# A change to a kernel

A Trainium2 kernel in raw Bass. Each change is traced through the code before it is run; then its result is given, and at the end why.

## The kernel

This version passes the check below. Parts that the changes do not touch are left out, as marked.

~~~python
import concourse.bass as bass
from concourse import mybir
F32 = mybir.dt.float32
BF16 = mybir.dt.bfloat16
F32R = mybir.dt.float32r
U32 = mybir.dt.uint32
ALU = mybir.AluOpType
ACT = mybir.ActivationFunctionType
AX = mybir.AxisListType.X
P = 128
C = 256
CT = C // P
NB, T = 4, 256
TOK = NB * T
TT = TOK // P
HALF = 512
NH = TOK // HALF
# ... lines 18 to 23 left out
def half(h):
    return slice(h * HALF, (h + 1) * HALF)
# ... lines 26 to 31 left out
        self.sem, self.n = nc.alloc_semaphore(name), 0
# ... lines 33 to 35 left out
class Signal:
    def __init__(self, sem, base=0):
        self.sem, self.base, self.total = sem, base, base
    def up(self, n=1):
        self.total += n
        return self.sem
    def at(self, n):
        return self.sem, self.base + n
# ... lines 44 to 46 left out
        self.base = (nc.sbuf_base + 63) // 64 * 64
        self.signals, self.spare, self.kept = {}, [], set()
        self.v_steps, self.a_steps = Steps(nc, "vector_steps"), Steps(nc, "scalar_steps")
        self.fences = nc.alloc_semaphore("stage_fence")
        self.pairs = [nc.alloc_psum_tensor(f"bank{i}", [P, 2, 512], F32) for i in range(4)]
        self.banks = [self.pairs[i // 2][:, i % 2, :] for i in range(8)]
        b = self.buf
        self.XT, self.XC = b("residual", [P, CT, TOK]), b("conditioned", [P, CT, TOK])
        self.ident, self.identb = b("ident", [P, P]), b("identb", [P, P], BF16)
# ... lines 56 to 83 left out
    def at(self, base):
        self.base = base
# ... lines 86 to 98 left out
        at = self.d["vec_offsets"][name] + n
# ... lines 100 to 106 left out
def arrive(k, e):
    e.drain().then_inc(k.fences, 1)
def leave(k, e, n):
    e.wait_ge(k.fences, 4 * n)
def mm(e, out, pairs, start=True, stop=True):
    last = None
    for n, (lhs, rhs) in enumerate(pairs):
        last = e.matmul(out, lhs, rhs, start=start and n == 0, stop=stop and n == len(pairs) - 1, skip_group_check=True)
    return last
# ... lines 116 to 118 left out
def wkv_vector(k, e, jobs, finish=1):
    for at, (l, ct) in enumerate(jobs):
# ... lines 121 to 126 left out
        for b in range(NB):
            dec = k.decay[:, l, ct, b:b + 1]
            now, later = slice(b * T, (b + 1) * T), slice(b * T + 1, (b + 1) * T)
            for x, before, behind in ((k.ekv, k.nf, nb), (k.ek, k.df, db)):
                xs = x[:, ct, now]
                e.tensor_tensor_scan(before[:, later], xs[:, 0:T - 1], dec.to_broadcast([P, T - 1]), 0.0, ALU.add, ALU.mult).then_inc(k.v_steps.sem, 1)
                k.v_tick()
                yield
                e.tensor_tensor_scan(behind[:, now][:, ::-1], dec.to_broadcast([P, T]), xs[:, ::-1], 0.0, ALU.mult, ALU.add).then_inc(k.v_steps.sem, 1)
# ... lines 136 to 166 left out
    l, ct = job
# ... lines 168 to 183 left out
    for l, ct in jobs:
# ... lines 185 to 220 left out
    for ct in range(CT):
# ... lines 222 to 241 left out
def start_sync(k, e):
# ... lines 243 to 246 left out
    e.dma_start(k.ident[:, :], d["ident"]).then_inc(k["load_ident"].up(16), 16)
# ... lines 248 to 257 left out
        e.tensor_scalar(k.kvg[:, :, now], k.kv[:, :, now], k.gain[:, b:b + 1], None, ALU.mult).then_inc(k["side_gained"].up(), 1)
# ... lines 259 to 261 left out
    e.tensor_tensor(k.ekv[:, :, half(h)], k.ek[:, :, half(h)], k.kvg[:, :, half(h)], ALU.mult).then_inc(k["side_weighted"].up(), 1)
def first_exponent(k, e, q):
    h, ct = q // 2, q % 2
# ... lines 265 to 267 left out
def first_scans(k, e, q, x, before, behind, done):
    h, ct = q // 2, q % 2
    for i in range(2):
        b, o = 2 * h + i, ct * HALF + i * T
        dec, xs = k.decay[:, 0, ct, b:b + 1], x[:, ct, b * T:(b + 1) * T]
        e.tensor_tensor_scan(before[:, o + 1:o + T], xs[:, 0:T - 1], dec.to_broadcast([P, T - 1]), 0.0, ALU.add, ALU.mult).then_inc(done.up(), 1)
        e.tensor_tensor_scan(behind[:, o:o + T][:, ::-1], dec.to_broadcast([P, T]), xs[:, ::-1], 0.0, ALU.mult, ALU.add).then_inc(done.up(), 1)
# ... lines 275 to 280 left out
    h, ct = q // 2, q % 2
# ... lines 282 to 291 left out
    h, ct = q // 2, q % 2
# ... lines 293 to 375 left out
def first_den_tensor(k, e, q):
    ct = q % 2
# ... lines 378 to 381 left out
    mm(e, k.banks[2 + ct][:, :], [(k.ident[:, :], a[:, half(ct)]) for a in (k.df, k.nb[1], k.euk)]).then_inc(k["first_den"].up(), 1)
def first_num_tensor(k, e, q):
    ct = q % 2
# ... lines 385 to 387 left out
    mm(e, k.banks[4 + ct][:, :], [(k.ident[:, :], a[:, half(ct)]) for a in (k.nf, k.nb[0], k.db[0])]).then_inc(k["first_num"].up(), 1)
# ... lines 389 to 436 left out
def linear_spread_vector(k, e, p):
# ... lines 438 to 442 left out
    e.tensor_tensor(m.ql[i][:, :, :], q, m.lamq[:, p % 2, :].unsqueeze(1).to_broadcast([P, 2, P]), ALU.mult).then_inc(k["l0_queries"].up(), 1)
    for j in range(m.BY_VECTOR):
        e.tensor_scalar(m.bdq[i][:, j, :], m.qs[i][:, :], m.heads[:, j:j + 1], None, ALU.mult).then_inc(k["l0_queries"].up(), 1)
def linear_vector(k, e):
    m, banks = k.linear, k.banks
# ... lines 448 to 475 left out
    for n in range(m.UNITS + 1):
# ... lines 477 to 490 left out
        if n < m.UNITS and n % 2 == 0:
# ... lines 492 to 495 left out
            e.tensor_tensor(m.kt[s % 2][:, :].rearrange("p (h d) -> p h d", d=16), banks[1][:, 0:P].rearrange("p (h d) -> p h d", d=16),
                            m.lamr[:, tile(t, 8)].unsqueeze(2).to_broadcast([P, 8, 16]), ALU.mult).then_inc(k["l0_rows_out"].up(), 1)
# ... lines 498 to 521 left out
    for ct in range(CT):
# ... lines 523 to 548 left out
def linear_query_scalar(k, e, p):
# ... lines 550 to 554 left out
    e.copy(m.qs[i][:, :], k.banks[0][:, :]).then_inc(k["l0_q_out"].up(), 1)
# ... lines 556 to 558 left out
def linear_key_scalar(k, e, p):
# ... lines 560 to 563 left out
    e.copy(m.kb[p % 2][:, :], k.banks[0][:, :]).then_inc(k["l0_k_out"].up(), 1)
def linear_values_scalar(k, e, n):
# ... lines 566 to 568 left out
    e.copy(k.linear.values(n), k.banks[7][:, tile(n % 2)].rearrange("p (h d) -> p h d", d=16)).then_inc(k["l0_values_out"].up(), 1)
def linear_scalar(k, e):
    m, banks = k.linear, k.banks
# ... lines 572 to 628 left out
def linear_tensor(k, e):
    m, banks = k.linear, k.banks
# ... lines 631 to 649 left out
    for n in range(m.UNITS + 1):
# ... lines 651 to 661 left out
        if n < m.UNITS and n % 2 == 0:
# ... lines 663 to 667 left out
            e.transpose(banks[1][:, 0:P], m.kb[i][:, tile(u)], k.ident[:, :]).then_inc(k["l0_rows"].up(), 1)
# ... lines 669 to 678 left out
        if n == 9:
            e.wait_ge(*k["l0_state_out"].at(5))
            e.wait_ge(*k["ternary_part"].at(2))
            mm(e, banks[1][:, HALF - 1:HALF], [(k.ones[:, :], m.partp[:, 0:1])]).then_inc(k["ternary_sum"].up(), 1)
# ... lines 683 to 719 left out
    for ct in range(CT):
# ... lines 721 to 728 left out
def rows_tensor(k, e, src, n, done):
    for tt in range(TT):
        last = e.transpose(k.banks[6 + tt // 4][0:n, tile(tt % 4)], src[:, tt, :], k.ident[:, :])
        if tt % 4 == 3:
            last.then_inc(done.up(), 1)
def rows_vector(k, e, n, dst, done):
    for h in range(NH):
        e.wait_ge(*done.at(h + 1))
        e.tensor_copy(dst[0:n, half(h)], k.banks[6 + h][0:n, :]).then_inc(k.v_steps.sem, 1)
        last = k.v_tick()
    return last
def pick_top(k, e, scores, taken, hot, revi, tmp, n, after):
    def bc(a):
        return a.unsqueeze(2).to_broadcast([P, TT, n])
    mx, src = tmp[:, 0, :, 0], scores
    e.wait_ge(k.v_steps.sem, after)
# ... lines 745 to 758 left out
class Top1:
    E, F = 8, 512
    FT = F // P
    BLOCKS = TOK // P + E - 1
    NG, ND, NX = 3, 4, 3
    PARTS = 0, 2, 8, BLOCKS
    def __init__(self, k):
# ... lines 766 to 770 left out
        low = k.base
# ... lines 772 to 789 left out
        self.s = [b(f"m0_s{i}", [P, HALF]) for i in range(4)]
# ... lines 791 to 800 left out
def top1_ahead_sync(k, e):
# ... lines 802 to 805 left out
    e.dma_start(m.sorted.rearrange("(s p) c -> p s c", p=P), m.zero[:, :].unsqueeze(1).to_broadcast([P, m.BLOCKS, C])).then_inc(k["m0_cleared"].up(16), 16)
# ... lines 807 to 823 left out
def top1_places(k, e):
    m, banks, E = k.top1, k.banks, k.top1.E
# ... lines 826 to 830 left out
    def wide(a):
        return a[:, :].unsqueeze(2).to_broadcast([P, E, TT])
# ... lines 833 to 838 left out
    e.tensor_tensor(m.place[:, :, :], m.cum[:, :, :], m.tot[:, :, :], ALU.subtract)
# ... lines 840 to 846 left out
    e.tensor_tensor(m.begin[:, :], m.ends[:, :], m.tiles[:, :], ALU.subtract).then_inc(st, 1)
# ... lines 848 to 857 left out
    e.tensor_tensor(m.beyond[:, :, :], m.slots().unsqueeze(2).to_broadcast([P, m.BLOCKS, E]),
                    m.ends[:, :].unsqueeze(1).to_broadcast([P, m.BLOCKS, E]), ALU.is_ge).then_inc(st, 1)
# ... lines 860 to 869 left out
def top1_shared_add(k, e, part):
    for h in range(NH):
        e.wait_ge(*k["m0_shared_down"].at(4 * part + 3 + h))
        for c in range(CT):
            o = k.XT[:, c, half(h)]
            e.tensor_tensor(o, o, k.banks[c * NH + h][:, :], ALU.add).then_inc(k["m0_shared_added"].up(), 1)
def top1_vector(k, e):
    m, banks = k.top1, k.banks
# ... lines 878 to 885 left out
    e.drain().then_inc(k["m0_hot"].up(), 1)
# ... lines 887 to 903 left out
    for h in range(NH):
# ... lines 905 to 914 left out
def top1_scalar(k, e):
    m, banks = k.top1, k.banks
# ... lines 917 to 926 left out
    def x_out(s):
# ... lines 928 to 930 left out
        e.copy(flat(m.xs[s % 2][:, :, :]), banks[0][:, 0:C]).then_inc(k["m0_xs"].up(), 1)
    x_out(0)
    for s in range(m.BLOCKS + 2):
# ... lines 934 to 941 left out
        if o >= 0:
# ... lines 943 to 946 left out
            e.copy(m.o[i][:, :], banks[6 + o % 2][:, 0:C]).then_inc(k["m0_out"].up(), 1)
        o = s - 1
        if 0 <= o < m.BLOCKS:
# ... lines 950 to 952 left out
            e.copy(flat(m.ht[o % 2][:, :, :]), banks[1][:, :]).then_inc(k["m0_ht"].up(), 1)
# ... lines 954 to 986 left out
def top1_tensor(k, e):
    m, banks, F = k.top1, k.banks, k.top1.F
    e.wait_ge(*k["load_m0_router"].at(32))
    token_logits_tensor(k, e, 1, m.wr, m.E, banks[0], k["m0_logits"])
    for tt in range(TT):
        for c in range(CT):
            last = e.transpose(banks[1 + tt // 2][:, tt % 2 * C + c * P:tt % 2 * C + (c + 1) * P], k.XC[:, c, tile(tt)], k.ident[:, :])
# ... lines 994 to 996 left out
    for bank, w in ((banks[6], m.before()), (banks[7], k.ones[:, :])):
# ... lines 998 to 1000 left out
    def shared(n, last):
# ... lines 1002 to 1011 left out
        if o >= last - 4:
            e.wait_ge(*k["m0_shared_product"].at(o + 1))
            for c in range(CT):
                done = mm(e, banks[c * NH + o % 2][:, :], [(m.sd[:, o // 2, tile(c)], m.s[o % 4][:, :])], start=o % 4 < 2, stop=o % 4 >= 2)
# ... lines 1016 to 1018 left out
    def turn_x(s):
# ... lines 1020 to 1022 left out
        for c in range(CT):
            last = e.transpose(banks[0][:, tile(c)], m.xst[:, s, tile(c)], k.ident[:, :])
# ... lines 1025 to 1028 left out
    for s in range(m.BLOCKS + 2):
# ... lines 1030 to 1048 left out
        if 0 <= o < m.BLOCKS:
# ... lines 1050 to 1052 left out
            for j in range(m.FT):
                last = e.transpose(banks[1][:, tile(j)], m.h[o % 2][:, tile(j)], k.ident[:, :])
# ... lines 1055 to 1060 left out
    for h in range(NH):
        e.wait_ge(*k[f"m0_fetched{h}"].at(16 * TT // 2))
        for c in range(CT):
            for x in range(4):
                last = e.transpose(banks[4 + 2 * h + c][:, tile(x)], m.back[:, 4 * h + x, tile(c)], k.ident[:, :])
            last.then_inc(k["m0_back"].up(), 1)
class Banded:
    NG, Q = 16, 16
    W = T // Q
    KEYS = 2 * Q + Q + NG
    NW = HALF // Q
    GROUPS = 2 * TT
    NS = 3
    def __init__(self, k):
        k.at(k.factor_at[2])
        b = k.buf
        self.xn = b("b_xn", [P, CT, TOK])
# ... lines 1078 to 1080 left out
        self.msk32, self.hot32 = b("b_msk32", [P, 2, HALF]), b("b_hot32", [P, P])
        k.at(k.backward_at)
        self.o4 = b("b_o4", [P, 4, TOK])
# ... lines 1084 to 1086 left out
        self.msk = b("b_msk", [P, 2, HALF], BF16)
# ... lines 1088 to 1090 left out
        self.vw = b("b_vw", [P, TOK // 32, C])
        low = k.base
        self.rs = b("b_rs", [P, TOK])
# ... lines 1094 to 1097 left out
        self.qs = b("b_qs", [P, HALF])
        self.rows = k.nc.dram_tensor("b_values", [NB, 3 * self.Q + T, C], F32).ap()
# ... lines 1100 to 1105 left out
def banded_sync(k, e):
# ... lines 1107 to 1114 left out
    e.dma_start(m.rows[:, 0:first, :].rearrange("b r c -> r b c"), m.zero[:, :].unsqueeze(1).to_broadcast([first, NB, C])).then_inc(k["store_b_zero"].up(16), 16)
    e.wait_ge(*k["b_vg_out"].at(1))
    for i in range(2):
        e.dma_start(m.vw[64 * i + 48:64 * i + 64, :, :], m.vg[:, :].unsqueeze(1).to_broadcast([m.NG, TOK // 32, C])).then_inc(k["load_b_vg"].up(16), 16)
    e.wait_ge(*k["store_b_zero"].at(16))
    for b in range(NB):
        e.wait_ge(*k["b_values_out"].at(2 * b + 2))
        e.dma_start(m.rows[b, first:first + T, :].rearrange("(t p) c -> p t c", p=P), m.values()[:, 2 * b:2 * b + 2, :]).then_inc(k[f"store_b_v{b}"].up(16), 16)
    for b in range(NB):
        e.wait_ge(*k[f"store_b_v{b}"].at(16))
        for i in range(2):
            for j in range(3):
                at, to = 64 * i + m.Q * j, m.vw[64 * i + m.Q * j:64 * i + m.Q * (j + 1), 8 * b:8 * b + 8, :]
                for t in range(2):
                    rows = m.rows[b, P * t + at:P * t + at + 64, :].rearrange("(w r) c -> r w c", r=m.Q)
                    e.dma_start(to[:, 4 * t:4 * t + 4, :], rows).then_inc(k[f"load_b_v{b}"].up(16), 16)
def banded_blocks(k, e, n, queries, done):
# ... lines 1132 to 1135 left out
    src = queries[:, tile(g)].rearrange("p (w q) -> p w q", q=m.Q).unsqueeze(2).to_broadcast([P, 8, 8, m.Q])
    own = m.heads[:, :].unsqueeze(1).unsqueeze(3).to_broadcast([P, 8, 8, m.Q])
# ... lines 1138 to 1144 left out
def banded_vector(k, e):
    m, banks = k.banded, k.banks
# ... lines 1147 to 1149 left out
    def wide(i, o):
        return m.st[:, i, o % 4, :].unsqueeze(2).to_broadcast([P, 8, m.KEYS])
    for h in range(NH):
        e.wait_ge(*k["b_mean"].at(h + 1))
        mean = m.rs[:, half(h)].unsqueeze(1).to_broadcast([P, CT, HALF])
        e.tensor_tensor(m.xn[:, :, half(h)], k.XC[:, :, half(h)], mean, ALU.subtract).then_inc(k["b_centred"].up(), 1)
# ... lines 1156 to 1159 left out
    for i in range(2):
        e.tensor_copy(m.kw[i][:, :, 3 * m.Q:], banks[3][:, tile(i, m.NG)].unsqueeze(1).to_broadcast([P, m.NW, m.NG])).then_inc(k["b_kg_out"].up(), 1)
# ... lines 1162 to 1164 left out
    for n in range(m.GROUPS + 1):
# ... lines 1166 to 1174 left out
        if n < m.GROUPS:
# ... lines 1176 to 1182 left out
            e.tensor_tensor(s, scores, wide(0, n), ALU.subtract).then_inc(k["b_shifted"].up(), 1)
# ... lines 1184 to 1190 left out
def banded_keys(k, e, n, bank):
# ... lines 1192 to 1199 left out
    for i in range(3):
        e.copy(kw[:, :, 2 - i:, tile(i, m.Q)], src[:, :, 0:m.W - 2 + i, :]).then_inc(k["b_keys"].up(), 1)
def banded_queries(k, e, n, bank):
# ... lines 1203 to 1206 left out
    e.copy(m.qs[:, :], bank[:, :]).then_inc(k["b_queries"].up(), 1)
def banded_scalar(k, e):
    m, banks = k.banded, k.banks
    for h in range(NH):
# ... lines 1211 to 1214 left out
    for h in range(NH):
# ... lines 1216 to 1219 left out
    for tt in range(TT):
        e.wait_ge(*k["b_values"].at(tt + 1))
        e.copy(m.values()[:, tt, :], banks[tt % 3][:, 0:C]).then_inc(k["b_values_out"].up(), 1)
    banded_keys(k, e, 0, banks[5])
    for n in range(m.GROUPS + 3):
        o = n - 2
        if 0 <= o < m.GROUPS:
# ... lines 1227 to 1229 left out
            e.copy(flat(m.pt[o % 2][:, :, :]), banks[2][:, :]).then_inc(k["b_turned_out"].up(), 1)
# ... lines 1231 to 1243 left out
def banded_out(k, e, o):
# ... lines 1245 to 1251 left out
    for i in range(4):
        rows = slice(32 * i, 32 * i + 32)
        dst = m.o4[rows, 2 * hh:2 * hh + 2, h * HALF + g * P:h * HALF + (g + 1) * P].rearrange("p a (w q) -> p w a q", q=m.Q)
        e.copy(dst, mixed[rows, :, 2 * i:2 * i + 2, :]).then_inc(k["b_out"].up(), 1)
def banded_pool(k, e):
# ... lines 1257 to 1265 left out
    for h in range(NH):
# ... lines 1267 to 1272 left out
def banded_tensor(k, e):
    m, banks = k.banded, k.banks
    for h in range(NH):
# ... lines 1276 to 1301 left out
    for n in range(m.GROUPS + 2):
# ... lines 1303 to 1321 left out
        if o >= 0:
# ... lines 1323 to 1325 left out
            for i in range(4):
                last = e.transpose(banks[2][:, tile(i)], flat(m.s[o % m.NS][:, 2 * i:2 * i + 2, :]), k.ident[:, :])
# ... lines 1328 to 1340 left out
        if o >= 0:
# ... lines 1342 to 1351 left out
            for w in range(8):
                i, j = w % 2, w // 2
                rows = slice(64 * i, 64 * i + 64)
                last = e.matmul(out[:, i, tile(j)], m.vw[rows, 16 * h + 4 * g + j, tile(hh)], m.pt[o % 2][rows, j, :], start=True, stop=True, skip_group_check=True)
# ... lines 1356 to 1359 left out
class Lora:
# ... lines 1361 to 1364 left out
    def __init__(self, k):
        k.at(k.high)
        b, E, F, FT = k.buf, self.E, self.F, self.FT
        low = k.base
        k.at(k.ahead)
        self.wr, self.revi = b("r_wr", [P, CT, E]), b("r_revi", [P, TT, E])
        k.at(low)
        self.w1, self.w3, self.w2 = b("r_w1", [P, CT, F]), b("r_w3", [P, CT, F]), b("r_w2", [P, FT, C])
        self.b1, self.b3, self.a2, self.b2 = b("r_b1", [P, CT, F]), b("r_b3", [P, CT, F]), b("r_a2", [P, FT, C]), b("r_b2", [P, CT, C])
# ... lines 1374 to 1380 stand in the diff
        self.st = b("r_st", [P, 4, TT])
        k.at(low)
        after = k.base
        k.at(k.factor_at[2])
        self.maskx = b("r_maskx", [P, 2, CT, HALF])
        k.at(after)
# ... lines 1387 to 1392 stand in the diff
    def order(self):
        out = []
        for ft in range(self.FT + 1):
            if ft < self.FT:
                out.append((ft, 0))
            if ft > 0:
                out.append((ft - 1, 1))
        return out
def lora_ahead_sync(k, e):
    m, d = k.lora, k.d
    e.dma_start(m.wr[:, :, :], d["r_router"]).then_inc(k["load_r_router"].up(16), 16)
# ... lines 1404 to 1412 stand in the diff
    m, banks, E = k.lora, k.banks, k.lora.E
    def bc(a, n=E):
        return a.unsqueeze(2).to_broadcast([P, TT, n])
# ... lines 1416 to 1421 stand in the diff
    e.tensor_reduce(st[:, 0, :], pr, AX, ALU.max).then_inc(k.v_steps.sem, 1)
    settled()
    e.tensor_tensor(pr, pr, bc(st[:, 0, :]), ALU.subtract).then_inc(k["r_shifted"].up(), 1)
    e.wait_ge(*k["r_exp"].at(1))
    e.tensor_reduce(st[:, 0, :], pr, AX, ALU.add).then_inc(k.v_steps.sem, 1)
# ... lines 1427 to 1438 left out
        e.tensor_reduce(st[:, i, :], m.tmp[:, 1, :, 0:8], AX, ALU.add).then_inc(k.v_steps.sem, 1)
        settled()
    e.tensor_tensor(st[:, 2, :], st[:, 0, :], st[:, 1, :], ALU.add).then_inc(k.v_steps.sem, 1)
    settled()
    e.reciprocal(st[:, 2, :], st[:, 2, :]).then_inc(k.v_steps.sem, 1)
# ... lines 1444 to 1452 stand in the diff
        for c in range(CT):
            e.wait_ge(*k["r_spread_out"].at(6 * h + 2 * c + 2))
            if h:
                e.wait_ge(*k["r_down"].at(2))
            e.tensor_tensor(m.md[c][:, :], m.maskx[:, 1, c, :], m.maskx[:, 0, c, :], ALU.subtract).then_inc(k.v_steps.sem, 1)
# ... lines 1458 to 1463 left out
        for x, (ft, i) in enumerate(units):
# ... lines 1465 to 1472 left out
            if x == 0:
                e.wait_ge(*k["r_spread_out"].at(6 * h + 6))
# ... lines 1475 to 1493 left out
            e.wait_ge(*k["r_down"].at(2 * h + c + 1))
            add_residual(k, e, h, c, banks[m.DOWN[h][c]])
def lora_scalar(k, e):
    m, banks = k.lora, k.banks
# ... lines 1498 to 1504 stand in the diff
            e.wait_ge(*k["r_low_sum"].at(2))
        for c in range(CT):
# ... lines 1507 to 1512 stand in the diff
        for x, (ft, i) in enumerate(units):
            n = 14 * h + x
            e.wait_ge(*k["r_up"].at(n + 1))
            before = [y for y in range(x) if units[y][1] == i]
            if before:
                e.wait_ge(*k["r_weighted"].at(14 * h + before[-1] + 1))
            e.activation(m.sl[i][:, :], banks[2 * (ft % 2)][:, :], ACT.Silu).then_inc(k["r_gate"].up(), 1)
            if x:
                step(background, 4)
# ... lines 1522 to 1527 stand in the diff
            e.wait_ge(*k["r_down"].at(2 * h))
        for ft in range(m.FT):
            e.wait_ge(*k["r_weighted"].at(14 * h + max(at[ft, 0], at[ft, 1]) + 1))
            e.tensor_tensor(m.ys[:, ft, :], m.y[0][ft % 3][:, :], m.y[1][ft % 3][:, :], ALU.add).then_inc(k["r_y_sum"].up(), 1)
def lora_tensor(k, e):
# ... lines 1533 to 1539 stand in the diff
        for b, w in zip(m.LOW[h][c], (m.a1, m.a3)):
# ... lines 1541 to 1550 stand in the diff
    def low(h, ft, i):
        e.wait_ge(*k["r_weighted"].at(14 * h + at[ft, i] + 1))
        for c in range(CT):
            last = e.matmul(banks[4 + 2 * i + c][:, :], m.a2[:, ft, tile(c)], m.y[i][ft % 3][:, :], start=ft == 0, stop=ft == FT - 1, skip_group_check=True)
        last.then_inc(k["r_second"].up(), 1)
    def down(h, c):
        bank = banks[m.DOWN[h][c]][:, :]
# ... lines 1558 to 1562 left out
    def body(h):
        for x, (ft, i) in enumerate(units):
            b = 2 * (ft % 2)
            if i == 0:
                if ft >= 2:
                    e.wait_ge(*k["r_product"].at(14 * h + at[ft - 2, 1] + 1))
                if ft >= 2:
                    base(h, ft)
# ... lines 1571 to 1576 left out
                low(h, ft, 0)
                if ft > 0:
                    low(h, ft - 1, 1)
        low(h, FT - 1, 1)
    low_products(0, 0)
# ... lines 1582 to 1597 stand in the diff
    spread_masks(1, 0)
    e.wait_ge(*k["r_low_sum"].at(2))
    spread_masks(1, 1)
    down(0, 0)
    e.wait_ge(*k["r_spread_out"].at(10))
    low_products(1, 0)
    spread_weights(1)
    down(0, 1)
    e.wait_ge(*k["r_spread_out"].at(12))
    base(1, 1)
# ... lines 1608 to 1614 left out
class Grouped:
    D, KV, R = 128, 4, 4
    SC = float(128) ** -0.5
    STEPS = 4 * NH
# ... lines 1619 to 1621 left out
    def __init__(self, k):
# ... lines 1623 to 1625 left out
        self.sq, self.turn = [b(f"g_sq{i}", [P, HALF]) for i in range(2)], [b(f"g_turn{i}", [P, HALF]) for i in range(2)]
        self.rs = b("g_rs", [P, R + 1, HALF])
# ... lines 1628 to 1630 left out
        q, v, self.mean = b("g_q0", [P, R + 1, HALF]), b("g_v0", [P, HALF]), b("g_mean", [P, CT * (R + 1)])
        assert k.lora.first < k.base - 32 and k.base <= k.lora.first + 4 * TOK
        k.at(k.lora.first + 4 * TOK)
        self.wqk = b("g_wqk", [P, CT, (R + 1) * D])
        self.q, self.th = [q, b("g_q1", [P, R + 1, HALF])], [b(f"g_th{i}", [P, R, HALF]) for i in range(2)]
        self.v, self.st = [v, b("g_v1", [P, HALF])], b("g_st", [P, 3, 2 * self.UNITS])
        self.pp = [b(f"g_p{i}", [P, self.W]) for i in range(self.UNITS)]
        self.pt = [b(f"g_pt{i}", [P, HALF]) for i in range(2)]
        self.end = k.base
def both(a):
    return a.rearrange("p (b t) -> p b t", b=2)
def table(a):
    return a.unsqueeze(1).to_broadcast([a.shape[0], 2, T])
def grouped_ahead_sync(k, e):
    m, d = k.grouped, k.d
    e.wait_ge(*k["r_spread"].at(12))
# ... lines 1647 to 1710 left out
def grouped_centre(k, e, g):
# ... lines 1712 to 1718 left out
    e.tensor_tensor(heads, heads, m.mean[:, :].unsqueeze(2).to_broadcast([P, CT * (m.R + 1), D]), ALU.subtract).then_inc(k["g_centred"].up(), 1)
# ... lines 1720 to 1727 left out
def grouped_rotate(k, e, f, j):
# ... lines 1729 to 1743 left out
    e.tensor_tensor(o, o, turn[:, :], ALU.subtract if j < 4 else ALU.add).then_inc(k["g_rotated"].up(), 1)
# ... lines 1745 to 1775 left out
def grouped_add(k, e, l, c):
# ... lines 1777 to 1779 left out
    if l >= m.STEPS - 2 and c == CT - 1:
        e.drain().then_inc(k["residual"].up(), 1)
# ... lines 1782 to 1873 left out
    bank = k.banks[(9 * f + j) % 2]
# ... lines 1875 to 1906 left out
def grouped_turned_out(k, e, a, b, j):
# ... lines 1908 to 1911 left out
    e.copy(m.pt[n % 2][:, :], grouped_turned_bank(k, a, n)[:, :]).then_inc(k["g_turned_out"].up(), 1)
# ... lines 1913 to 2003 left out
    bank = grouped_free(k, e, f, j)
# ... lines 2005 to 2008 left out
    bank = grouped_free(k, e, f, 5 + i)
# ... lines 2010 to 2018 left out
        at = (f % 2) * 4 + x
# ... lines 2020 to 2031 left out
    bank = k.banks[3 + n % 2]
# ... lines 2033 to 2037 left out
def grouped_transpose(k, e, a, b, j):
# ... lines 2039 to 2044 left out
    for hd in range(m.R):
        last = e.transpose(grouped_turned_bank(k, a, n)[:, tile(hd)], m.pp[4 * b + hd][:, tile(j)], k.ident[:, :])
# ... lines 2047 to 2123 left out
class Quantised:
    I = 704
# ... lines 2126 to 2129 left out
    def __init__(self, k):
        b, I, IT, ROWS = k.buf, self.I, self.IT, self.ROWS
# ... lines 2132 to 2135 left out
        low = k.base
# ... lines 2137 to 2172 left out
def quantised_weights(k, e, i):
# ... lines 2174 to 2177 left out
    else:
        src, dst, inv = m.w2f[:, :, :], m.w2t[:, :, :], m.inv[:, 2 * m.I:m.ROWS * P].unsqueeze(1).to_broadcast([P, m.IT, C])
# ... lines 2180 to 2195 left out
def quantised_vector(k, e):
    m, banks, I = k.quantised, k.banks, k.quantised.I
    e.wait_ge(*k["load_q_scales"].at(16))
    for n in range(TT + 7):
        tt = n - 7
        if 0 <= tt < TT:
# ... lines 2202 to 2206 left out
            if tt % 4 == 3:
                e.drain().then_inc(k["residual"].up(), 1)
# ... lines 2209 to 2242 left out
def quantised_scalar(k, e):
    m, banks, I = k.quantised, k.banks, k.quantised.I
    pb = [banks[5][:, :].bitcast(BF16), banks[6][:, :].bitcast(BF16)]
    for n in range(TT + 6):
        tt = n - 5
        if 0 <= tt < TT:
# ... lines 2249 to 2252 left out
            e.copy(flat(m.hqt[i][:, 0:m.IT - 1, :]), pb[1][:, 0:(m.IT - 1) * P]).then_inc(k["q_ht_out"].up(), 1)
            e.copy(m.hqt[i][0:64, m.IT - 1, :], pb[1][0:64, (m.IT - 1) * P:m.IT * P]).then_inc(k["q_ht_out"].up(), 1)
        tt = n - 2
        if 0 <= tt < TT:
# ... lines 2257 to 2260 left out
            e.copy(flat(m.xqt[i][:, :, :]), pb[0][:, 0:C]).then_inc(k["q_xt_out"].up(), 1)
        tt = n
        if 0 <= tt < TT:
# ... lines 2264 to 2266 left out
            e.copy(m.xt[tt % 2][:, :], banks[4][:, 0:C]).then_inc(k["q_rows_out"].up(), 1)
# ... lines 2268 to 2297 left out
    m, banks, I = k.quantised, k.banks, k.quantised.I
# ... lines 2299 to 2352 left out
class Selective:
    EI, N, ET = 512, 16, 4
# ... lines 2355 to 2365 left out
        self.bc3, self.pick3 = b("s_bc3", [6 * N, TOK], BF16), b("s_pick3", [6 * N, 2 * N], BF16)
        self.rs, self.r1 = b("s_rs", [P, TOK]), b("s_r1", [P, TOK])
        self.rest = [b(f"s_rest{i}", [2 * N, HALF]) for i in range(2)]
        self.middle = [b(f"s_middle{i}", [2 * N, HALF], BF16) for i in range(2)]
# ... lines 2370 to 2389 left out
    bank, n = k.banks[4 * h + et][:, :].rearrange("p (b t) -> p b t", b=2), 3 * (4 * h + et)
# ... lines 2391 to 2396 left out
def selective_rows(k, e):
    m, N = k.selective, k.selective.N
    bank, rest, middle = k.banks[4][0:2 * N, :], m.rest[0][:, :], m.middle[0][:, :]
# ... lines 2400 to 2403 left out
    e.tensor_tensor(rest, bank, m.bc3[0:2 * N, half(0)], ALU.subtract).then_inc(k.v_steps.sem, 1)
    e.wait_ge(k.v_steps.sem, k.v_tick())
    e.tensor_copy(middle, rest).then_inc(k.v_steps.sem, 1)
    e.wait_ge(k.v_steps.sem, k.v_tick())
    e.tensor_tensor(rest, rest, middle, ALU.subtract).then_inc(k.v_steps.sem, 1)
# ... lines 2409 to 2425 left out
def selective_vector(k, e):
    m, banks, N, ET = k.selective, k.banks, k.selective.N, k.selective.ET
    for i in range(3):
        e.tensor_copy(m.pick3[2 * N * i:2 * N * (i + 1), :], k.ident[0:2 * N, 0:2 * N]).then_inc(k["s_picks"].up(), 1)
# ... lines 2430 to 2471 left out
    for ct in range(CT):
        selective_add(k, e, 1, ct)
def selective_scalar(k, e):
    m, banks, ET, N = k.selective, k.banks, k.selective.ET, k.selective.N
# ... lines 2476 to 2483 left out
    def low_out(h):
        e.wait_ge(*k["s_low"].at(h + 1))
        e.copy(m.r1[:, half(h)], banks[5 if h else 0][:, :]).then_inc(k["s_low_out"].up(), 1)
# ... lines 2487 to 2498 left out
    def pair_out(p):
        e.wait_ge(*k["s_spread_b"].at(2 * p + 2))
        e.copy(m.rep[:, 2 * p:2 * p + 2, :], k.pairs[3][:, :, :]).then_inc(k["s_rep"].up(2), 2)
    def spread_out(r):
# ... lines 2503 to 2505 left out
        e.copy(m.rep[:, r % 16, :], banks[7][:, :]).then_inc(k["s_rep"].up(), 1)
    def decays(n):
        h, et, np = m.JOBS[n]
# ... lines 2509 to 2548 left out
    e.copy(m.rest[1][:, :], banks[4][0:2 * N, :]).then_inc(k["s_late_rows"].up(), 1)
    pair_out(2)
    for n in range(len(m.JOBS)):
        if n >= 2:
            decays(n)
        if n == 2:
            pair_out(3)
            for et in range(ET):
                e.activation(m.diag[:, et, :], k.ident[:, :], ACT.Copy, scale=k.vcol("s_wd", et)).then_inc(k["s_diag"].up(), 1)
# ... lines 2558 to 2560 left out
        if n == 8:
            e.wait_ge(*k["s_late_rows"].at(1))
            e.copy(m.bc3[0:2 * N, half(1)], m.rest[1][:, :]).then_inc(k["s_late_high"].up(), 1)
        if n == 13:
            e.wait_ge(*k["s_late_rest"].at(1))
            e.copy(m.middle[1][:, :], m.rest[1][:, :]).then_inc(k["s_late_middle"].up(), 1)
            e.copy(m.bc3[2 * N:4 * N, half(1)], m.rest[1][:, :]).then_inc(k["s_late_middle"].up(), 1)
        if n == 22:
            e.wait_ge(*k["s_late_rest"].at(2))
            e.copy(m.bc3[4 * N:6 * N, half(1)], m.rest[1][:, :]).then_inc(k["s_rows_late"].up(), 1)
# ... lines 2571 to 2590 left out
def selective_pool(k, e):
# ... lines 2592 to 2602 left out
    for n, (h, et, np) in enumerate(m.JOBS):
        if n == 10:
            e.wait_ge(*k["s_late_high"].at(1))
            e.tensor_tensor(m.rest[1][:, :], m.rest[1][:, :], m.bc3[0:2 * N, half(1)], ALU.subtract).then_inc(k["s_late_rest"].up(), 1)
        if n == 16:
            e.wait_ge(*k["s_late_middle"].at(2))
            e.tensor_tensor(m.rest[1][:, :], m.rest[1][:, :], m.middle[1][:, :], ALU.subtract).then_inc(k["s_late_rest"].up(), 1)
# ... lines 2610 to 2626 left out
        e.tensor_tensor(m.bu[n % m.NBU][:, :, :], m.rep[:, 2 * np:2 * np + 2, :],
                        m.du[:, et, half(h)].unsqueeze(1).to_broadcast([P, 2, HALF]), ALU.mult).then_inc(k["s_input"].up(), 1)
# ... lines 2629 to 2632 left out
def selective_tensor(k, e):
    m, banks, ET, N = k.selective, k.banks, k.selective.ET, k.selective.N
    def spread_b(r):
# ... lines 2636 to 2640 left out
        mm(e, banks[7][:, :], [(m.pick3[:, x:x + 1].to_broadcast([6 * N, P]), m.bc3[:, half(r // 16)])]).then_inc(k["s_spread_b"].up(), 1)
    def spread_pair(p):
        if p:
            e.wait_ge(*k["s_rep"].at(2 * p))
        for i in range(2):
            x = 2 * p + i
            last = e.matmul(banks[6 + i][:, :], m.pick3[:, x:x + 1].to_broadcast([6 * N, P]), m.bc3[:, half(0)], start=True, stop=True, skip_group_check=True)
        last.then_inc(k["s_spread_b"].up(2), 2)
    def spread_c(n):
        h, et, np = m.JOBS[n]
        for i in range(2):
            x = N + 2 * np + i
            last = e.matmul(banks[4 + i][:, :], m.pick3[:, x:x + 1].to_broadcast([6 * N, P]), m.bc3[:, half(h)], start=True, stop=True, skip_group_check=True)
# ... lines 2654 to 2661 left out
    def rows(h):
# ... lines 2663 to 2674 left out
    for h in range(NH):
# ... lines 2676 to 2685 left out
    rows(0)
# ... lines 2687 to 2690 left out
    rows(1)
# ... lines 2692 to 2694 left out
    for n in range(last + 1):
# ... lines 2696 to 2712 left out
        if n:
# ... lines 2714 to 2719 left out
            for i in range(2):
                summed = e.matmul(banks[6][:, :], k.ident[:, :], m.bu[(n - 1) % m.NBU][:, i, :], start=np == 0 and i == 0,
# ... lines 2722 to 2756 left out
    for ct in range(CT):
        project(1, ct, ET - 1)
class Top4:
    E, I, K = 16, 176, 4
    Q = E * I // P
    SI = 2 * I
    SHARED = 3 * NH
    UNITS = SHARED + Q * NH
    def __init__(self, k):
# ... lines 2766 to 2770 left out
        self.rows, self.rows3 = b("e_rows", [E, TOK]), b("e_rows3", [96, TOK], BF16)
        self.lg = b("e_lg", [P, TT, 2 * E])
        self.pr, self.bi, self.hot, self.tk = [b(n, [P, TT, E]) for n in ("e_pr", "e_bi", "e_hot", "e_tk")]
        self.tmp, self.st, self.middle = b("e_tmp", [P, 2, TT, 16]), b("e_st", [P, TT]), b("e_middle", [E, TOK], BF16)
# ... lines 2775 to 2777 left out
        self.xs = [b(f"e_xs{i}", [P, CT, TOK], F32R) for i in range(2)]
        self.sel, self.selb = [b(f"e_sel{j}", [96, P]) for j in range(4)], [b(f"e_selb{j}", [96, P], BF16) for j in range(2)]
        self.cf = [b(f"e_cf{j}", [P, HALF]) for j in range(4)]
        self.s = [b(f"e_s{i}", [P, HALF]) for i in range(4)]
        self.h = [[b(f"e_h{i}{j}", [P, HALF], F32R) for j in range(2)] for i in range(4)]
    def shared_rows(self, n):
        return min(P, self.SI - (n // NH) * P)
# ... lines 2785 to 2791 left out
def top4_sync(k, e):
    m, d = k.top4, k.d
    for q in range(m.Q):
# ... lines 2795 to 2800 left out
        e.dma_start(m.sel[j][:, :], d["e_sel"][q // 2, q % 2]).then_inc(k[f"load_e_weights{j}"].up(16), 16)
def top4_loaded(k, e, q):
    e.wait_ge(*k[f"load_e_weights{q % 4}"].at(48 * (q // 4 + 1)))
def top4_pick(k, e, q):
# ... lines 2805 to 2808 left out
    e.tensor_copy(m.selb[q % 2][:, :], m.sel[q % 4][:, :]).then_inc(k["e_picked"].up(), 1)
def top4_product(k, e, n):
    m = k.top4
    rows = m.shared_rows(n) if n < m.SHARED else P
    s = m.s[n % 4][0:rows, :]
    e.wait_ge(*k["e_gate"].at(n + 1))
    e.tensor_tensor(s, s, k.banks[5 + 2 * (n % 2)][0:rows, :], ALU.mult).then_inc(k["e_product"].up(), 1)
    return s
def top4_vector(k, e):
    m, banks, E = k.top4, k.banks, k.top4.E
    pr, bi, hot, tk, st = m.pr[:, :, :], m.bi[:, :, :], m.hot[:, :, :], m.tk[:, :, :], m.st
    def bc(a):
        return a.unsqueeze(2).to_broadcast([P, TT, E])
    def rowb(n):
        return m.srow[:, n, :].unsqueeze(1).to_broadcast([P, TT, E])
    def settled():
        e.wait_ge(k.v_steps.sem, k.v_tick())
    for h in range(NH):
        e.wait_ge(*k["e_x_high"].at(h + 1))
        e.tensor_tensor(m.xs[1][:, :, half(h)], k.XC[:, :, half(h)], m.xs[0][:, :, half(h)], ALU.subtract).then_inc(k["e_x_low"].up(), 1)
# ... lines 2829 to 2836 left out
    e.tensor_tensor(pr, pr, bc(st[:, :]), ALU.subtract).then_inc(k["e_shifted"].up(), 1)
# ... lines 2838 to 2855 left out
    r = m.rows[:, :]
    for h in range(NH):
        e.wait_ge(*k["e_rows_turned"].at(h + 1))
        e.tensor_copy(r[:, half(h)], banks[2 + h][0:E, :]).then_inc(k["e_rows_out"].up(), 1)
    e.wait_ge(*k["e_rows_out"].at(NH))
    e.wait_ge(*k["e_zeroed"].at(1))
    e.tensor_copy(m.rows3[0:E, :], r).then_inc(k.v_steps.sem, 1)
    settled()
    e.tensor_tensor(r, r, m.rows3[0:E, :], ALU.subtract).then_inc(k.v_steps.sem, 1)
    settled()
    e.tensor_copy(m.middle[:, :], r).then_inc(k.v_steps.sem, 1)
    settled()
    e.tensor_copy(m.rows3[32:32 + E, :], m.middle[:, :])
    e.tensor_tensor(r, r, m.middle[:, :], ALU.subtract).then_inc(k.v_steps.sem, 1)
    settled()
    e.tensor_copy(m.rows3[64:64 + E, :], r).then_inc(k["e_rows_ready"].up(), 1)
    top4_pick(k, e, 0)
    for n in range(m.K - 1, m.UNITS + 1):
        x = n - 1 - m.SHARED
        if x >= 0:
            hi, lo = m.h[x % 4]
            e.wait_ge(*k["e_hidden_high"].at(x + 1))
            e.tensor_tensor(lo[:, :], m.s[(n - 1) % 4][:, :], hi[:, :], ALU.subtract).then_inc(k["e_hidden_low"].up(), 1)
# ... lines 2879 to 2887 left out
    for h in range(NH):
        e.wait_ge(*k["e_down"].at(m.UNITS - 1 + h))
        for c in range(CT):
            add_residual(k, e, h, c, banks[c * NH + h])
def top4_split(k, e, q):
# ... lines 2893 to 2896 left out
    e.copy(m.wsp[q % 2][0][:, :, :, :], m.wgu[q % 4][:, :, :, :]).then_inc(k["e_weights_high"].up(), 1)
    if q >= 4:
        e.wait_ge(*k["e_down"].at(m.SHARED + 2 * (q - 4) + 2))
    e.copy(m.wdsp[q % 4][0][:, :], m.wd[q % 4][:, :]).then_inc(k["e_weights_high"].up(), 1)
def top4_scalar(k, e):
    m, banks, E = k.top4, k.banks, k.top4.E
    pr = m.pr[:, :, :]
    for h in range(NH):
        conditioned(k, e, 7, h)
        e.copy(m.xs[0][:, :, half(h)], k.XC[:, :, half(h)]).then_inc(k["e_x_high"].up(), 1)
# ... lines 2907 to 2913 left out
    def spread_out(n):
        x = n - m.SHARED
        if 0 <= x < m.UNITS - m.SHARED:
# ... lines 2917 to 2919 left out
            e.copy(m.cf[x % 4][:, :], banks[4 + 2 * (n % 2)][:, :]).then_inc(k["e_spread_out"].up(), 1)
    for n in range(m.UNITS + 1):
        x = n - 1 - m.SHARED
        if x >= 0:
# ... lines 2924 to 2926 left out
            e.copy(m.h[x % 4][0][:, :], m.s[(n - 1) % 4][:, :]).then_inc(k["e_hidden_high"].up(), 1)
        if n < m.UNITS:
            rows = m.shared_rows(n) if n < m.SHARED else P
# ... lines 2930 to 2936 left out
            e.activation(m.s[n % 4][0:rows, :], banks[4 + 2 * (n % 2)][0:rows, :], ACT.Silu).then_inc(k["e_gate"].up(), 1)
# ... lines 2938 to 2940 left out
def top4_pool(k, e):
    m = k.top4
    e.memset(m.rows3[:, :], 0.0).then_inc(k["e_zeroed"].up(), 1)
    for q in range(m.Q):
        e.wait_ge(*k["e_weights_high"].at(2 * q + 1))
        e.tensor_tensor(m.wsp[q % 2][1][:, :, :, :], m.wgu[q % 4][:, :, :, :], m.wsp[q % 2][0][:, :, :, :], ALU.subtract).then_inc(k["e_weights_low"].up(), 1)
        e.wait_ge(*k["e_weights_high"].at(2 * q + 2))
        e.tensor_tensor(m.wdsp[q % 4][1][:, :], m.wd[q % 4][:, :], m.wdsp[q % 4][0][:, :], ALU.subtract).then_inc(k["e_weights_low"].up(), 1)
def top4_tensor(k, e):
    m, banks = k.top4, k.banks
# ... lines 2951 to 2953 left out
    def spread(n):
        x = n - m.SHARED
        if 0 <= x < m.UNITS - m.SHARED:
# ... lines 2957 to 2960 left out
            mm(e, banks[4 + 2 * (n % 2)][:, :], [(m.selb[x // 2 % 2][:, :], m.rows3[:, half(x % 2)])]).then_inc(k["e_spread"].up(), 1)
    for n in range(m.UNITS + 2):
        if n < m.UNITS:
            gate, up, h = banks[4 + 2 * (n % 2)], banks[5 + 2 * (n % 2)], n % 2
            if n < m.SHARED:
                if n >= 2:
                    e.wait_ge(*k["e_product"].at(n - 1))
                f, rows, x = (n // 2) * P, m.shared_rows(n), [k.XC[:, c, half(h)] for c in range(CT)]
                mm(e, gate[0:rows, :], [(m.sg[:, c, f:f + rows], x[c]) for c in range(CT)])
                mm(e, up[0:rows, :], [(m.sg[:, c, m.SI + f:m.SI + f + rows], x[c]) for c in range(CT)]).then_inc(k["e_up"].up(), 1)
# ... lines 2971 to 2981 left out
        if n == 3:
            e.wait_ge(*k["e_coefficients"].at(1))
            for tt in range(TT):
                turned = e.transpose(banks[2 + tt // 4][0:m.E, tile(tt % 4)], m.pr[:, tt, :], k.ident[:, :])
# ... lines 2986 to 2988 left out
            e.wait_ge(*k["e_rows_out"].at(NH))
        for o in (() if n < 3 else (0, 1) if n == 3 else (n - 2,)):
# ... lines 2991 to 2996 left out
            for c in range(CT):
                if o < m.SHARED:
                    rows = m.shared_rows(o)
                    pairs = [(m.sd[0:rows, o // 2, tile(c)], m.s[o % 4][0:rows, :])]
# ... lines 3001 to 3003 left out
                last = mm(e, banks[c * NH + h][:, :], pairs, start=o < 2, stop=o >= m.UNITS - 2)
# ... lines 3005 to 3007 left out
def build_program(nc, d, out):
# ... lines 3009 to 3080 left out
    for h in range(NH):
# ... lines 3082 to 3084 left out
def _constants(np):
    c = {}
    c["ident"] = np.eye(128, dtype=np.float32)
    c["l0_dist"] = (np.arange(128)[:, None] - np.arange(129)[None, :]).astype(np.float32)
    c["l0_steps"] = -np.arange(128, dtype=np.float32)
    for n in (8, 16):
        c[f"revi{n}"] = np.broadcast_to((n - np.arange(n)).astype(np.float32), (128, 8, n)).copy()
    late = np.ones((8, 8), np.float32)
    late[:, 0] = 0.0
    c["m0_const"] = np.concatenate([np.broadcast_to(np.arange(15, dtype=np.float32), (128, 15)), np.arange(128, dtype=np.float32)[:, None],
                                    np.broadcast_to(late.reshape(64), (128, 64)), np.triu(np.ones((128, 128), np.float32), 1)], 1)
    c["sel16"] = np.broadcast_to(np.eye(16, dtype=np.float32)[:, :, None], (16, 16, 128)).copy()
# ... lines 3097 to 3099 left out
    mask = np.where(seen, 0.0, -1e30).astype(np.float32)[:, None, None, :].repeat(2, 1).repeat(8, 2)
    mask[:, 0, 0, 0:32] = -1e30
    mask[:, 0, 2, 0:16] = -1e30
    mask[16:] = 0.0
    c["b_mask"] = mask.reshape(128, 2, 512)
    c["b_hot"] = (j % 16 == i).astype(np.float32)
# ... lines 3106 to 3120 stand in the diff
    c["rope_sin"] = np.concatenate([np.sin(fr), -np.sin(fr)], 0).astype(np.float32)
    es = np.zeros((11, 2, 96, 128), np.float32)
    for f in range(16 * 176):
        for part in range(3):
            es[f // 256, (f // 128) % 2, 32 * part + f // 176, f % 128] = 1.0
    c["e_sel"] = es
    return c
def _layout(inputs, np):
# ... lines 3129 to 3152 left out
    ofs, at = {}, 0
# ... lines 3154 to 3173 left out
    r["r_a1"], r["r_a3"] = km(a["L1_ffn_A1"].reshape(256, 256).T), km(a["L1_ffn_A3"].reshape(256, 256).T)
# ... lines 3175 to 3186 left out
    r["q_rows1"] = km(np.concatenate([w1, np.zeros((128, 256), np.float32)], 0))
    r["q_rows2"] = km(w2)
    r["q_w1"] = km(w1.T)
    r["q_w2"] = km(np.concatenate([w2.T, np.zeros((64, 256), np.float32)], 0))
# ... lines 3191 to 3203 left out
    r["e_shared_down"] = km(np.concatenate([sd, np.zeros((32, 256), np.float32)], 0))
# ... lines 3205 to 3220 left out
~~~

## The check

Each version is built for the chip and then run in the instruction-level simulator with its race detector on. The run must end, and the outputs must be finite and agree with the reference within bounds. A version can fail by a data race, a semaphore race, a deadlock, NaN or inf, wrong values, a read of memory that it has not written, or a refusal by the build. The simulator fills memory that was never written with NaN and refuses most reads of bytes that still belong to an earlier tile.

## Change 1, to the kernel above

~~~diff
--- before.py
+++ after.py
@@ -1374,7 +1374,8 @@
         self.first = k.base
         self.rows = b("r_rows", [18, TOK])
         self.a1, self.a3 = b("r_a1", [P, CT, C]), b("r_a3", [P, CT, C])
-        self.sel, self.selx = b("r_sel", [18, 2, P]), b("r_selx", [18, 2, CT, P])
+        self.selx = b("r_selx", [18, 2, CT, P], BF16)
+        self.rows3, self.pick3 = b("r_rows3", [96, TOK], BF16), b("r_pick3", [96, 32], BF16)
         low = k.base
         self.pr = b("r_pr", [P, TT, E])
         self.hot, self.tmp = b("r_hot", [P, TT, 18]), b("r_tmp", [P, 2, TT, 16])
@@ -1387,6 +1388,10 @@
         self.rwb = b("r_rwb", [P, 2, HALF])
         self.am = [[b(f"r_am{i}{j}", [P, CT, HALF]) for j in range(2)] for i in range(2)]
         self.ys = b("r_ys", [P, FT, HALF])
+        after = k.base
+        k.at(after - 4 * HALF)
+        self.middle = b("r_middle", [18, TOK], BF16)
+        k.at(after)
         self.y = [[b(f"r_y{i}{j}", [P, HALF]) for j in range(3)] for i in range(2)]
         self.sl = [b(f"r_sl{i}", [P, HALF]) for i in range(2)]
         self.md, self.u2, self.u3 = self.sl, self.am[0][0], [self.am[0][1][:, c, :] for c in range(CT)]
@@ -1404,9 +1409,8 @@
     e.dma_start(m.revi[:, :, :], d["revi8"]).then_inc(k["load_r_router"].up(16), 16)
 def lora_sync(k, e):
     m, d = k.lora, k.d
-    for a, name in ((m.a1, "r_a1"), (m.a3, "r_a3"), (m.sel, "r_sel")):
+    for a, name in ((m.a1, "r_a1"), (m.a3, "r_a3")):
         e.dma_start(a[:, :, :], d[name]).then_inc(k["load_r_first"].up(16), 16)
-    e.dma_start(m.selx[:, :, :, :], d["r_selx"]).then_inc(k["load_r_first"].up(16), 16)
     for a, name in ((m.w1, "r_w1"), (m.w3, "r_w3"), (m.b1, "r_b1"), (m.b3, "r_b3"), (m.a2, "r_a2"), (m.b2, "r_b2"), (m.w2, "r_w2")):
         e.dma_start(a[:, :, :], d[name]).then_inc(k["load_r"].up(16), 16)
 def lora_vector(k, e):
@@ -1416,6 +1420,10 @@
     def settled():
         e.wait_ge(k.v_steps.sem, k.v_tick())
     pr, st, hot = m.pr[:, :, :], m.st, m.hot
+    for i in range(3):
+        e.tensor_copy(m.pick3[32 * i:32 * (i + 1), :], k.ident[0:32, 0:32]).then_inc(k["r_tables"].up(), 1)
+    e.tensor_copy(m.selx[:, :, :, :].rearrange("r i c (q p) -> r (i c q) p", p=32),
+                  k.ident[0:18, 0:16].unsqueeze(2).to_broadcast([18, 16, 32])).then_inc(k["r_tables"].up(), 1)
     e.wait_ge(*k["r_logits"].at(1))
     e.tensor_copy(flat(pr), banks[6][:, 0:TT * E]).then_inc(k.v_steps.sem, 1)
     settled()
@@ -1444,9 +1452,10 @@
     settled()
     for i in range(2):
         e.tensor_tensor(hot[:, :, 16 + i], st[:, i, :], st[:, 2, :], ALU.mult).then_inc(k["r_hot"].up(), 1)
-    n = rows_vector(k, e, 18, m.rows, k["r_rows_turned"])
-    e.wait_ge(k.v_steps.sem, n)
-    e.drain().then_inc(k["r_rows_ready"].up(), 1)
+    e.wait_ge(*k["r_zeroed"].at(1))
+    for h in range(NH):
+        e.wait_ge(*k["r_rows_turned"].at(h + 1))
+        e.tensor_copy(m.rows3[0:18, half(h)], banks[6 + h][0:18, :]).then_inc(k["r_rows_high"].up(), 1)
     units = m.order()
     for h in range(NH):
         background = wkv_vector(k, e, [(4 + h, 0), (4 + h, 1)])
@@ -1498,7 +1507,9 @@
     e.wait_ge(*k["r_shifted"].at(1))
     e.activation(m.pr[:, :, :], m.pr[:, :, :], ACT.Exp).then_inc(k["r_exp"].up(), 1)
     units = m.order()
-    e.wait_ge(*k["r_rows_ready"].at(1))
+    for h in range(NH):
+        e.wait_ge(*k["r_rows_turned"].at(h + 1))
+        e.copy(m.rows[:, half(h)], banks[6 + h][0:18, :]).then_inc(k["r_rows_kept"].up(), 1)
     for h in range(NH):
         background = wkv_scalar(k, e, [(4 + h, 0), (4 + h, 1)])
         if h:
@@ -1507,6 +1518,12 @@
             for i in range(2):
                 e.wait_ge(*k["r_spread"].at(6 * h + 2 * c + i + 1))
                 e.copy(m.maskx[:, i, c, :], banks[m.SELX[h][c][i]][:, :]).then_inc(k["r_spread_out"].up(), 1)
+        if h == 0:
+            e.wait_ge(*k["r_rest"].at(1))
+            e.copy(m.middle[:, :], m.rows[:, :]).then_inc(k["r_middle"].up(), 1)
+            e.copy(m.rows3[32:50, :], m.rows[:, :]).then_inc(k["r_middle"].up(), 1)
+            e.wait_ge(*k["r_rest"].at(2))
+            e.copy(m.rows3[64:82, :], m.rows[:, :]).then_inc(k["r_rows_parts"].up(), 1)
         for i in range(2):
             e.wait_ge(*k["r_spread"].at(6 * h + 4 + i + 1))
             e.copy(m.rwb[:, i, :], banks[m.SEL[h][i]][:, :]).then_inc(k["r_spread_out"].up(), 1)
@@ -1522,6 +1539,12 @@
         run_out(background)
 def lora_pool(k, e):
     m = k.lora
+    e.memset(m.rows3[:, :], 0.0).then_inc(k["r_zeroed"].up(), 1)
+    e.wait_ge(*k["r_rows_kept"].at(2))
+    e.wait_ge(*k["r_rows_high"].at(2))
+    e.tensor_tensor(m.rows[:, :], m.rows[:, :], m.rows3[0:18, :], ALU.subtract).then_inc(k["r_rest"].up(), 1)
+    e.wait_ge(*k["r_middle"].at(2))
+    e.tensor_tensor(m.rows[:, :], m.rows[:, :], m.middle[:, :], ALU.subtract).then_inc(k["r_rest"].up(), 1)
     for h in range(NH):
         at = {u: n for n, u in enumerate(m.order())}
         if h:
@@ -1533,7 +1556,7 @@
     m, banks, FT = k.lora, k.banks, k.lora.FT
     e.wait_ge(*k["load_r_router"].at(32))
     token_logits_tensor(k, e, 3, m.wr, m.E, banks[6], k["r_logits"])
-    e.wait_ge(*k["load_r_first"].at(64))
+    e.wait_ge(*k["load_r_first"].at(32))
     units = m.order()
     at = {u: n for n, u in enumerate(units)}
     def low_products(h, c):
@@ -1541,10 +1564,10 @@
             mm(e, banks[b][:, :], [(w[:, x, tile(c)], k.XC[:, x, half(h)]) for x in range(CT)]).then_inc(k["r_low"].up(), 1)
     def spread_masks(h, c):
         for i, b in enumerate(m.SELX[h][c]):
-            mm(e, banks[b][:, :], [(m.selx[:, i, c, :], m.rows[:, half(h)])]).then_inc(k["r_spread"].up(), 1)
+            mm(e, banks[b][:, :], [(m.selx[:, i, c, :], m.rows3[0:18, half(h)])]).then_inc(k["r_spread"].up(), 1)
     def spread_weights(h):
         for i, b in enumerate(m.SEL[h]):
-            mm(e, banks[b][:, :], [(m.sel[:, i, :], m.rows[:, half(h)])]).then_inc(k["r_spread"].up(), 1)
+            mm(e, banks[b][:, :], [(m.pick3[:, 16 + i:17 + i].to_broadcast([96, P]), m.rows3[:, half(h)])]).then_inc(k["r_spread"].up(), 1)
     def base(h, ft):
         for j, w in enumerate((m.w1, m.w3)):
             mm(e, banks[2 * (ft % 2) + j][:, :], [(w[:, c, tile(ft)], k.XC[:, c, half(h)]) for c in range(CT)], stop=False)
@@ -1582,16 +1605,19 @@
     low_products(0, 1)
     e.wait_ge(*k["r_hot"].at(2))
     rows_tensor(k, e, m.hot, 18, k["r_rows_turned"])
-    e.wait_ge(*k["r_rows_ready"].at(1))
+    e.wait_ge(*k["r_tables"].at(4))
+    e.wait_ge(*k["r_rows_high"].at(1))
     spread_masks(0, 0)
+    e.wait_ge(*k["r_rows_high"].at(2))
+    e.wait_ge(*k["r_rows_kept"].at(2))
     spread_masks(0, 1)
     e.wait_ge(*k["load_r"].at(112))
     e.wait_ge(*k["r_spread_out"].at(2))
     base(0, 0)
-    e.wait_ge(*k["r_spread_out"].at(4))
-    spread_weights(0)
     e.wait_ge(*k["r_low_masked"].at(8))
     base(0, 1)
+    e.wait_ge(*k["r_rows_parts"].at(1))
+    spread_weights(0)
     body(0)
     e.wait_ge(*k["r_product"].at(14))
     base(1, 0)
@@ -3106,15 +3132,6 @@
     c["b_heads"] = (i // 16 == np.arange(8)[None, :]).astype(np.float32)
     diag = np.where(j <= i, 0.0, -1e30).astype(np.float32)
     c["causal"] = np.concatenate([diag, np.zeros((128, 128), np.float32), diag], 1)
-    sel = np.zeros((18, 2, 128), np.float32)
-    sel[16, 0], sel[17, 1] = 1.0, 1.0
-    c["r_sel"] = sel
-    selx = np.zeros((18, 2, 2, 128), np.float32)
-    for k in range(2):
-        for ct in range(2):
-            for p in range(128):
-                selx[8 * k + ct * 4 + p // 32, k, ct, p] = 1.0
-    c["r_selx"] = selx
     inv = 1.0 / 1000000.0 ** (np.arange(0, 128, 2, dtype=np.float32) / 128)
     fr = np.outer(inv, np.arange(256, dtype=np.float32)).astype(np.float32)
     c["rope_cos"] = np.concatenate([np.cos(fr), np.cos(fr)], 0).astype(np.float32)
~~~

### Trace

1. The hunks, in order.
- `Lora.__init__`: `sel` goes, `selx` becomes BF16, and `rows3` [96, TOK] and `pick3` [96, 32] are added in BF16.
- `middle` [18, TOK] BF16 is placed at `after - 4 * HALF`, over the tail of `ys`.
- `lora_sync`: two DMAs on `load_r_first` instead of four.
- `lora_vector`: four table copies on `r_tables`. A wait on `r_zeroed` and two copies `banks[6 + h]` to `rows3[0:18]` on `r_rows_high` replace `rows_vector` and the drain on `r_rows_ready`.
- `lora_scalar`: two copies `banks[6 + h]` to `rows` on `r_rows_kept`; three split copies on `r_middle` and `r_rows_parts`.
- `lora_pool`: a memset of `rows3` and two subtractions on `r_rest`.
- `lora_tensor`: the load wait goes from 64 to 32, the spreads read `rows3`, new waits are added, and `spread_weights(0)` moves after `base(0, 1)`.
- `_constants`: `r_sel` and `r_selx` are removed.

2. Load count. Two DMAs at 16 give 32, and the wait is `k["load_r_first"].at(32)`. The numbers agree.

3. The tables. Is `selx` the same as the removed constant? The view `r (i c q) p` has index 8i + 4c + q in 0..15, and the source is `ident[r, 8i + 4c + q]` broadcast over 32 columns. The old table had a 1 in row `8 * k + ct * 4 + p // 32`, which is the same. Rows 16 and 17 are zero in both. `pick3` stacks a 32×32 identity at partitions 0, 32 and 64, so column 16 + i selects rows 16 + i, 48 + i and 80 + i: the three parts of weight i. TensorE waits `k["r_tables"].at(4)` before its first spread, and four increments exist.

4. The three-part split. VectorE writes the high part after `r_zeroed`. GpSimd waits `r_rows_kept` 2 and `r_rows_high` 2, subtracts, and raises `r_rest` to 1. ScalarE then writes `middle` and `rows3[32:50]`, which raises `r_middle` to 2. GpSimd waits for 2, subtracts `middle`, and raises `r_rest` to 2. ScalarE writes `rows3[64:82]`, and TensorE waits `r_rows_parts` 1 before `spread_weights(0)`. Both inputs of each subtraction start at partition 0, and GpSimd touches SBUF only. Rows 18..31, 50..63 and 82..95 hold the memset's zeros. Three BF16 parts carry about 24 bits, so precision is kept. The ScalarE writes of `rows3` follow the memset through `r_rest`.

5. Who reads banks 6 and 7 after the transposes? `rows_tensor(k, e, m.hot, 18, k["r_rows_turned"])` writes `banks[6 + tt // 4][0:18, ...]`. Trips tt = 0..3 fill bank 6 and increment to 1; tt = 4..7 fill bank 7 and increment to 2. Before the change one engine read these banks, in `rows_vector`, while ScalarE stood at `k["r_rows_ready"].at(1)` until VectorE had drained. That wait is removed. Now two readers exist:
- VectorE: `e.wait_ge(*k["r_rows_turned"].at(h + 1))`, then `e.tensor_copy(m.rows3[0:18, half(h)], banks[6 + h][0:18, :])`.
- ScalarE: `e.wait_ge(*k["r_rows_turned"].at(h + 1))`, then `e.copy(m.rows[:, half(h)], banks[6 + h][0:18, :])`.

6. Does anything order these two reads? For h = 0 both wait for `r_rows_turned` to reach 1 and both read bank 6, partitions 0..17, all 512 columns, quadrant 0. ScalarE's previous instruction is the Exp on `r_exp`, long finished, since `r_hot` follows from it. VectorE's previous work is the `r_hot` products, which the transposes themselves wait for, plus the wait on `r_zeroed`. Both engines are therefore released by the same increment. ScalarE never waits on `r_rows_high`, and VectorE never waits on `r_rows_kept`; the lines around both loops are printed in the diff. For h = 1 the same holds on bank 7 at value 2. The Trainium skill, "PSUM — Partial Sum Buffer", states that two engines on one bank × quadrant at once raise `PSUM_COLLISION`, a ScalarE read against a VectorE read included, and that colliding readers get wrong data. This is a bank conflict with no semaphore between its two sides on any schedule.

7. TensorE writes after the new waits. `spread_masks(0, 0)` runs after `r_rows_high` 1 only. At that point ScalarE's read of bank 6 and both reads of bank 7 may be outstanding. If `SELX[0][0]` held bank 6 or 7 this would be a second race. `spread_masks(0, 1)` waits for both semaphores at 2, which covers all four reads. The `SELX` table is left out, so the first spread stays open.

8. The removed wait `k["r_spread_out"].at(4)` before `spread_weights(0)`. ScalarE issues the four `maskx` copies before the split copies, and `r_rows_parts` comes from the last split copy. `r_low_masked` 8 also precedes, and VectorE waits `r_spread_out` at 2c + 2 = 4 for c = 1 in the mask loop; the lines that raise `r_low_masked` are left out. If they follow that wait, banks reused by `SEL[0]` are free.

9. Deadlock from the new order? TensorE waits `r_low_masked` 8 before `spread_weights(0)`. The printed mask loop needs `r_spread_out` 2 and 4, which come from `spread_masks`. The wait for 6 stands later, at `x == 0` of the unit loop. ScalarE's wait on `r_rest` 1 needs only `r_rows_kept` and `r_rows_high`, both issued earlier. The counts on `r_spread` stay in order: 1..4 for masks, 5 and 6 for weights. The printed waits form no cycle.

10. `middle` over `ys`. Its row is 1024 × 2 = 2048 bytes, equal to `4 * HALF`, so it covers `ys[:, FT - 1, :]` on partitions 0..17. GpSimd writes `ys` after `r_weighted`, which follows the weight spread, `r_rows_parts` and `r_rest` 2. The last read of `middle` has thus completed before that write. The name is written by ScalarE before GpSimd reads it, through `r_middle` 2.

11. Space. Removed: 1024 bytes of `sel` and 1024 from halving `selx`. Added: 2048 + 64. Net growth is 64 bytes. The assertion `k.base <= k.lora.first + 4 * TOK` concerns `rows`, which has not moved. `Grouped` places `wqk` from `first + 4 * TOK` after `r_spread` 12, when the last spread has read `rows3`; the size of `wqk` involves left-out lines.

12. Forecast. The tables, the split, the counts and the alias of `middle` close. The fault of step 6 is met right after the first four transposes, before the open points of steps 7 and 8, and no line orders the two readers. The race detector is expected to report the ScalarE and VectorE reads of bank 6 as a PSUM bank conflict. The remaining doubt is whether it counts a read against a read.

Verdict before the run: it fails with a data race (chance of passing: 17 in 100).

### Result

The version failed with a data race.

~~~text
PsumBankConflict: PSUM bank conflict (core 0): Activation READ(bank3) and the earlier DVE READ(bank3) both use PSUM bank 6, partitions 0-31, and nothing orders them: the earlier instruction is DVE instruction #487 and engine Activation is only synchronized with DVE instructions through #486.
Prior Instruction I-4206 : DVE TensorCopy wait:S[side_gained]>=10 out=[dt.bfloat16@r_rows3_192_set:[[1024, 18], [1, 512]]] in=[dt.float32@bank3_set:[[1024, 18], [1, 512]]]  update:S[first_back]++1
Current Instruction I-4558 : ACT TensorCopy wait:S[side_gained]>=10 out=[dt.float32@r_rows_188_set:[[1024, 18], [1, 512]]] in=[dt.float32@bank3_set:[[1024, 18], [1, 512]]]  update:S[side_weighted]++1
~~~

## Trying a fix

Step 6 found it. `bank3_set` is the pair tensor whose first half is PSUM bank 6: I-4206 is VectorE's copy to `rows3`, I-4558 ScalarE's to `rows`, both released by one wait. ScalarE must wait for `r_rows_high`; TensorE needs VectorE's copy first. The same wait mends bank 7.

~~~diff
--- before.py
+++ after.py
@@ -1509,5 +1509,5 @@
     units = m.order()
     for h in range(NH):
-        e.wait_ge(*k["r_rows_turned"].at(h + 1))
+        e.wait_ge(*k["r_rows_high"].at(h + 1))
         e.copy(m.rows[:, half(h)], banks[6 + h][0:18, :]).then_inc(k["r_rows_kept"].up(), 1)
     for h in range(NH):
~~~

`r_rows_high` at h + 1 is raised when VectorE's read of bank 6 + h completes, and that read follows the transposes, so both orders reach ScalarE. VectorE waits there only for `r_zeroed` and `r_rows_turned`, so no cycle arises, and no count or space changes. What remains is the left-out `SELX` and `SEL` tables: `base(0, 0)` waiting only for `r_spread_out` 2 makes banks 0 and 1 likely for the first spread, clear of bank 6. Chance of passing: 86 in 100.

The patched version passed the check.

The run confirms the new order between the two readers; the patched version was not run on a chip. The patch cures the fault and keeps the change whole. It gives up the overlap of the two engines' reads of one bank; ScalarE's read of bank 6 may still overlap VectorE's read of bank 7. The forecast's banks 0 and 1 for the first spread are a guess at the left-out `SELX` table, marked likely.

## Why change 1 failed

The deciding rule is in the Trainium skill, "PSUM — Partial Sum Buffer": two engines must not access one bank × quadrant at once, reads against reads included. In the original kernel VectorE alone made this read, in `rows_vector`, and ScalarE stood at `r_rows_ready`. A chip would be harmed too: the page reports `PSUM_COLLISION` and wrong data for colliding readers when the accesses overlap.

The trace in hindsight. Step 6 decided it and holds. The message settles the doubt of step 12: a read against a read counts. Steps 7, 8 and 9 rested on left-out lines (`SELX`, `SEL`, the increments of `r_low_masked`), and step 11 on the size of `wqk`. The patched version keeps all those lines unchanged, including `spread_masks(0, 0)` behind `r_rows_high` 1 only, so the possible second race of step 7 and the doubts of steps 8, 9 and 11 drew no objection from the simulator. On a chip: not run.

To carry over. When a change adds a second engine that accesses a PSUM bank in a quadrant another engine already uses, check that one access is ordered after the other's completion, directly or through a chain of semaphores. A shared wait on the producer alone leaves the two unordered in the same bank and quadrant, which is a conflict even for two reads.
